# A change to a kernel

A Trainium2 kernel in Tile. Each change is traced through the code before it is run; then its result is given, and at the end why.

## The inputs

From the reference program:

~~~python
kernel_name = 'mk_perceiver_d1_seqx_r2_65d88d'
~~~

The reference program's inputs, by name, type and shape:

~~~text
x: float32 [1, 512, 512]
ctx_1024: float32 [1, 8192, 512]
L0_xattn_Wq: float32 [512, 1024]
L0_xattn_bq: float32 [1024]
L0_xattn_Wk: float32 [512, 1024]
L0_xattn_bk: float32 [1024]
L0_xattn_Wv: float32 [512, 1024]
L0_xattn_bv: float32 [1024]
L0_xattn_Wo: float32 [1024, 512]
L0_xattn_bo: float32 [512]
L0_attn_norm1_w: float32 [512]
L0_attn_norm2_w: float32 [512]
L0_attn_in_proj_w: float32 [2048, 512]
L0_attn_conv_w: float32 [1024, 1, 4]
L0_attn_conv_b: float32 [1024]
L0_attn_x_proj_w: float32 [64, 1024]
L0_attn_dt_proj_w: float32 [1024, 32]
L0_attn_dt_proj_b: float32 [1024]
L0_attn_A_log: float32 [1024, 16]
L0_attn_D: float32 [1024]
L0_attn_out_proj_w: float32 [512, 1024]
L0_attn_w1: float32 [2048, 512]
L0_attn_w3: float32 [2048, 512]
L0_attn_w2: float32 [512, 2048]
L0_ffn_router_w: float32 [16, 512]
L0_ffn_gate_up_w: float32 [16, 512, 1024]
L0_ffn_down_w: float32 [16, 512, 512]
L0_ffn_shared_gate_w: float32 [1024, 512]
L0_ffn_shared_up_w: float32 [1024, 512]
L0_ffn_shared_down_w: float32 [512, 1024]
~~~

## The kernel

This version passes the check below. Parts that the changes do not touch are left out, as marked.

~~~python
from contextlib import ExitStack
import concourse.bass as bass
import concourse.tile as tile
from concourse import mybir
from concourse.masks import make_identity
from concourse._compat import with_exitstack
F16 = mybir.dt.float16
F32 = mybir.dt.float32
AF = mybir.ActivationFunctionType
ALU = mybir.AluOpType
AX = mybir.AxisListType
PSUM = bass.MemoryType.PSUM
DRAM = bass.MemoryType.DRAM
P = 128
NQ = 512
DM = 512
NC4 = DM // P
NPAIR = 8
CH = 512
NCH = 8192 // CH
NT = CH // P
WS = 16.0
WF = 64.0
PSHIFT = 6.93
@with_exitstack
def perceiver_layer(ctx: ExitStack, tc: tile.TileContext, a: dict, out: bass.AP):
    nc = tc.nc
    const = ctx.enter_context(tc.tile_pool(name="const", bufs=1))
    scr = ctx.enter_context(tc.tile_pool(name="scr", bufs=1, space=DRAM))
    ident = const.tile([P, P], F32, name="ident")
    make_identity(nc, ident)
    x_sb = const.tile([P, 4, DM], F32, name="x_sb")
    nc.sync.dma_start(x_sb, a["x"])
    oT = const.tile([P, 2, NPAIR, NQ], F16, name="oT", tag="big16")
    oTh, oTl = oT[:, 0], oT[:, 1]
    ctx_d = [scr.tile([P, 2, NC4, CH], F16, name=f"ctx_d{c}") for c in range(NCH)]
    v_d = [
# ... lines 38 to 58 stand in the diff
        for i in range(4):
            nc.vector.bn_stats(st[:, i, :], src[:, i, :])
            nc.vector.bn_aggr(mv[:, i, :], st[:, i, :])
        return mv
    def layernorm(pool, dst, src, tag, eps=1e-5):
        mv = norm_stats(pool, src, tag)
        rs = pool.tile([P, 4], F32, name=f"rs_{tag}", tag="rs")
        nc.vector.tensor_scalar(rs, mv[:, :, 1], eps, None, ALU.add)
        nc.scalar.activation(rs, rs, AF.Sqrt)
        nc.vector.reciprocal(rs, rs)
        for i in range(4):
            nc.vector.tensor_scalar(
                dst[:, i, :], src[:, i, :], mv[:, i, 0:1], rs[:, i : i + 1], ALU.subtract, ALU.mult
            )
    def rmsnorm(pool, dst, src, tag, eps=1e-6):
        mv = norm_stats(pool, src, tag)
        ms = pool.tile([P, 4], F32, name=f"ms_{tag}", tag="ms")
        nc.vector.tensor_mul(ms, mv[:, :, 0], mv[:, :, 0])
        nc.vector.tensor_add(ms, ms, mv[:, :, 1])
        nc.vector.tensor_scalar(ms, ms, eps, None, ALU.add)
        nc.scalar.activation(ms, ms, AF.Sqrt)
        nc.vector.reciprocal(ms, ms)
        for i in range(4):
            nc.vector.tensor_scalar(dst[:, i, :], src[:, i, :], ms[:, i : i + 1], None, ALU.mult)
    def transpose_split(psp, tag, src, hi, lo, scale=None, full=None):
        for d in range(NC4):
            pt = psp.tile([P, NQ], F32, name=f"pt_{tag}", tag=tag)
            for i in range(4):
                nc.tensor.transpose(pt[:, i * P : (i + 1) * P], src[:, i, d * P : (d + 1) * P], ident)
            if scale is None:
                nc.scalar.copy(hi[:, d, :], pt)
                nc.vector.tensor_tensor(lo[:, d, :], pt, hi[:, d, :], ALU.subtract)
                if full is not None:
                    nc.scalar.copy(full[:, d, :], pt)
            else:
                sc = scale[:, d : d + 1]
                nc.scalar.activation(hi[:, d, :], pt, AF.Copy, scale=sc)
                nc.vector.scalar_tensor_tensor(lo[:, d, :], pt, sc, hi[:, d, :], ALU.mult, ALU.subtract)
    def split_dve(hi, lo, src):
        nc.vector.tensor_copy(hi, src)
        nc.vector.tensor_tensor(lo, src, hi, ALU.subtract)
    attn = ExitStack()
# ... lines 101 to 114 stand in the diff
        b = sb1.tile([P, 2, CH], F16, name=f"kb{i}")
        nc.gpsimd.memset(b[64:128], 0.0)
# ... lines 117 to 123 stand in the diff
    bq_sb = sb1.tile([P, NPAIR], F32, name="bq_sb")
    bk_sb = sb1.tile([P, NPAIR], F32, name="bk_sb")
    bv_sb = sb1.tile([P, NPAIR], F32, name="bv_sb")
    nc.sync.dma_start(bq_sb, a["bq"])
    nc.sync.dma_start(bk_sb, a["bk"])
    nc.sync.dma_start(bv_sb, a["bv"])
    nc.vector.tensor_scalar(bk_sb, bk_sb, WS, None, ALU.mult)
    def load_w(src, n, tag):
        st = sb2.tile([P, NC4, n], F32, name=f"wst_{tag}", tag="wst", bufs=1)
        nc.sync.dma_start(st, src)
        hi = sb2.tile([P, NC4, n], F16, name=f"wh_{tag}", tag=f"wh{tag}")
        lo = sb2.tile([P, NC4, n], F16, name=f"wl_{tag}", tag=f"wl{tag}")
        nc.scalar.activation(hi, st, AF.Copy, scale=WS)
        nc.vector.scalar_tensor_tensor(lo, st, WS, hi, ALU.mult, ALU.subtract)
        return hi, lo
    xTh = sb1.tile([P, NC4, NQ], F16, name="xTh")
    xTl = sb1.tile([P, NC4, NQ], F16, name="xTl")
    xn = sb2.tile([P, 4, DM], F32, name="xn", tag="runm", bufs=1)
    layernorm(sb1, xn, x_sb, "ln0")
    transpose_split(ps_j, "pj", xn, xTh, xTl)
    def mm3(ps, wh, wl, xh, xl, n, start=True, stop=True):
        for i in range(n):
            nc.tensor.matmul(ps, lhsT=wh(i), rhs=xh(i), start=start and i == 0, stop=False)
            nc.tensor.matmul(ps, lhsT=wh(i), rhs=xl(i), start=False, stop=False)
            nc.tensor.matmul(ps, lhsT=wl(i), rhs=xh(i), start=False, stop=stop and i == n - 1)
    def qproj(p):
        wh, wl = load_w(a["Wq"][p], P, "q")
        ps = ps_j.tile([P, NQ], F32, name=f"psq{p}", tag="pj")
        mm3(ps, lambda i: wh[:, i, :], lambda i: wl[:, i, :], lambda i: xTh[:, i, :], lambda i: xTl[:, i, :], NC4)
        q32 = sb2.tile([P, NQ], F32, name="q32", tag="t2k", bufs=2)
# ... lines 154 to 161 stand in the diff
            nc.sync.dma_start(qhh[64:128, hh, :], hl[s, 0, :])
            nc.sync.dma_start(qlm[0:64, hh, :], hl[s, 1, :])
        return qhh, qlm
# ... lines 165 to 171 stand in the diff
        nc.sync.dma_start(ctx_d[c], t)
        return t
    def ctx_load(c):
# ... lines 175 to 184 stand in the diff
        nc.vector.scalar_tensor_tensor(hl[:, 1, :], ps, bk, hl[:, 0, :], ALU.add, ALU.subtract)
        k = kpool.tile([P, 2, CH], F16, name="k")
        for hh in range(2):
# ... lines 188 to 226 stand in the diff
        nc.scalar.activation(r, pt[0:8, :], AF.Copy, bias=PSHIFT, scale=-1.0)
        for hh in range(2):
# ... lines 229 to 348 stand in the diff
    t1 = es.enter_context(tc.tile_pool(name="t1", bufs=1))
    wp = es.enter_context(tc.tile_pool(name="wp", bufs=3))
# ... lines 351 to 358 stand in the diff
    def accum(accs, xh, xl, w, n0, n, total):
        for j in range(n):
            k = n0 + j
            wh, wl = w[:, 0, j * 512 : j * 512 + 512], w[:, 1, j * 512 : j * 512 + 512]
            for i in range(4):
                sl = slice(i * P, (i + 1) * P)
                nc.tensor.matmul(accs[i], lhsT=xh(k)[:, sl], rhs=wh, start=k == 0, stop=False)
                nc.tensor.matmul(accs[i], lhsT=xh(k)[:, sl], rhs=wl, start=False, stop=False)
                nc.tensor.matmul(accs[i], lhsT=xl(k)[:, sl], rhs=wh, start=False, stop=k == total - 1)
    def block(ps, w, j, xh, xl):
        wr = w.rearrange("p x (b d m) -> p x b d m", b=2, d=NC4)
        mm3(ps, lambda i: wr[:, 0, j, i, :], lambda i: wr[:, 1, j, i, :], lambda i: xh[:, i, :], lambda i: xl[:, i, :], NC4)
    u_sb = t1.tile([P, 4, DM], F32, name="u_sb")
    hTh = t1.tile([P, NC4, NQ], F16, name="hTh")
    hTl = t1.tile([P, NC4, NQ], F16, name="hTl")
    h_sb = t1.tile([P, 4, DM], F32, name="h_sb")
    nw1 = t1.tile([P, NC4], F32, name="nw1")
    nw2 = t1.tile([P, NC4], F32, name="nw2")
    nc.sync.dma_start(nw1, a["nw1"])
    nc.sync.dma_start(nw2, a["nw2"])
    bo_bc = t1.tile([P, DM], F32, name="bo_bc")
    nc.sync.dma_start(bo_bc, a["bo"].to_broadcast((P, DM)))
    po = acc4("po")
    for i in range(4):
        w = piece("Wo", i)
        accum(po, lambda k: oTh[:, k, :], lambda k: oTl[:, k, :], w, 2 * i, 2, NPAIR)
    for i in range(4):
        nc.vector.scalar_tensor_tensor(x_sb[:, i, :], po[i], IW, x_sb[:, i, :], ALU.mult, ALU.add)
        nc.vector.tensor_add(x_sb[:, i, :], x_sb[:, i, :], bo_bc)
    layernorm(t1, u_sb, x_sb, "ln1")
    rmsnorm(t1, h_sb, u_sb, "rm1")
    transpose_split(psr, "pr", h_sb, hTh, hTl, scale=nw1)
    with tc.tile_pool(name="m1", bufs=1) as m1, tc.tile_pool(name="m2", bufs=2) as m2:
        cw = m1.tile([P, 8, 4], F32, name="cw")
        cb = m1.tile([P, 8], F32, name="cb")
        dtb = m1.tile([P, 8], F32, name="dtb")
        Dv = m1.tile([P, 8], F32, name="Dv")
        Av = m1.tile([P, 8, 16], F32, name="Av")
        for t, n in ((cw, "cw"), (cb, "cb"), (dtb, "dtb"), (Dv, "D"), (Av, "A")):
            nc.sync.dma_start(t, a[n])
        nc.scalar.activation(Av, Av, AF.Exp)
        nc.vector.tensor_scalar(Av, Av, -1.0, None, ALU.mult)
        xpf = m1.tile([P, 8, 64], F32, name="xpf")
        nc.sync.dma_start(xpf, a["xp"])
        xph = m1.tile([P, 8, 64], F16, name="xph")
        xpl = m1.tile([P, 8, 64], F16, name="xpl")
        nc.scalar.activation(xph, xpf, AF.Copy, scale=WF)
        nc.vector.scalar_tensor_tensor(xpl, xpf, WF, xph, ALU.mult, ALU.subtract)
        dtf = m1.tile([32, 1024], F32, name="dtf")
        nc.sync.dma_start(dtf, a["dtw"])
        dtw = m1.tile([P, 1024], F16, name="dtw")
        dtx = m1.tile([P, NQ], F16, name="dtx")
        nc.gpsimd.memset(dtw, 0.0)
        nc.gpsimd.memset(dtx, 0.0)
        nc.scalar.activation(dtw[0:32], dtf, AF.Copy, scale=WF)
        nc.vector.scalar_tensor_tensor(dtw[64:96], dtf, WF, dtw[0:32], ALU.mult, ALU.subtract)
        nc.scalar.copy(dtw[32:64], dtw[0:32])
        xin = const.tile([P, 8, NQ], F32, name="xin", tag="big16")
        yTh = m1.tile([P, 8, NQ], F16, name="yTh")
        yTl = m1.tile([P, 8, NQ], F16, name="yTl")
        for i in range(4):
            w = piece("inp", i)
            for j in range(2):
# ... lines 422 to 431 stand in the diff
                nc.scalar.activation(xin[:, eb, :], xc, AF.Silu, bias=cb[:, eb : eb + 1])
                split_dve(yTh[:, eb, :], yTl[:, eb, :], xin[:, eb, :])
        psd = psr.tile([64, NQ], F32, name="psd", tag="pr")
        mm3(psd, lambda i: xph[:, i, :], lambda i: xpl[:, i, :], lambda i: yTh[:, i, :], lambda i: yTl[:, i, :], 8)
        xd = m1.tile([64, NQ], F32, name="xd")
        nc.scalar.activation(xd, psd, AF.Copy, scale=IW)
        bc_d = scr.tile([32, NQ], F32, name="bc_d")
        nc.sync.dma_start(bc_d, xd[32:64])
        Bb = m1.tile([P, 16, NQ], F32, name="Bb")
        Cb = m1.tile([P, 16, NQ], F32, name="Cb")
        bc_f = bc_d.rearrange("(o n) t -> o (n t)", o=1)
        nc.sync.dma_start(Bb.rearrange("p n t -> p (n t)"), bc_f[:, 0 : 16 * NQ].to_broadcast((P, 16 * NQ)))
        nc.sync.dma_start(Cb.rearrange("p n t -> p (n t)"), bc_f[:, 16 * NQ :].to_broadcast((P, 16 * NQ)))
        nc.scalar.copy(dtx[0:32], xd[0:32])
        nc.vector.tensor_tensor(dtx[32:64], xd[0:32], dtx[0:32], ALU.subtract)
        nc.scalar.copy(dtx[64:96], dtx[0:32])
# ... lines 448 to 467 stand in the diff
                dA = m2.tile([P, 4, NQ], F32, name="dA")
                for n in range(4):
                    nc.scalar.activation(dA[:, n, :], dl, AF.Exp, scale=Av[:, b, 4 * q + n : 4 * q + n + 1])
                nc.gpsimd.memset(dA[:, :, 0:1], 0.0)
                hs = m2.tile([P, 4, NQ], F32, name="hs")
                nc.vector.tensor_tensor(
                    hs, Bb[:, 4 * q : 4 * q + 4, :], du.unsqueeze(1).to_broadcast((P, 4, NQ)), ALU.mult
                )
                hf = hs.rearrange("p n t -> p (n t)")
                nc.vector.tensor_tensor_scan(hf, dA.rearrange("p n t -> p (n t)"), hf, 0.0, ALU.mult, ALU.add)
# ... lines 478 to 490 stand in the diff
        px = acc4("px")
        for i in range(4):
            w = piece("outp", i)
            accum(px, lambda k: yTh[:, k, :], lambda k: yTl[:, k, :], w, 2 * i, 2, 8)
        for i in range(4):
            nc.vector.scalar_tensor_tensor(u_sb[:, i, :], px[i], IW, u_sb[:, i, :], ALU.mult, ALU.add)
    rmsnorm(t1, h_sb, u_sb, "rm2")
    transpose_split(psr, "pr", h_sb, hTh, hTl, scale=nw2)
    f2 = es.enter_context(tc.tile_pool(name="f2", bufs=2))
    def glu(pg, pu, gh, gl):
        s = f2.tile([P, NQ], F32, name="glus")
        nc.scalar.activation(s, pg, AF.Silu, scale=IW)
        nc.vector.scalar_tensor_tensor(s, pu, IW, s, ALU.mult, ALU.mult)
        nc.scalar.copy(gh, s)
        nc.vector.tensor_tensor(gl, s, gh, ALU.subtract)
    def ffn(accs, n, get, xh, xl, ng, total, w2):
        for i in range(n):
            (wa, ja), (wb, jb) = get(i)
            pg = psr.tile([P, NQ], F32, name="pg", tag="pr")
            block(pg, wa, ja, xh, xl)
            pu = psr.tile([P, NQ], F32, name="pu", tag="pr")
            block(pu, wb, jb, xh, xl)
            gh = f2.tile([P, NQ], F16, name="gh")
            gl = f2.tile([P, NQ], F16, name="gl")
            glu(pg, pu, gh, gl)
            wd, jd = w2(i)
            accum(accs, lambda k: gh, lambda k: gl, wd[:, :, jd * 512 : jd * 512 + 512], ng + i, 1, total)
    def cached(name):
        last = {}
        def get(i):
            if i // 2 not in last:
                last.clear()
                last[i // 2] = piece(name, i // 2)
            return last[i // 2], i % 2
        return get
    pm = acc4("pm")
    c1, c3, c2 = cached("w1"), cached("w3"), cached("w2")
    ffn(pm, 16, lambda i: (c1(i), c3(i)), hTh, hTl, 0, 16, c2)
    for i in range(4):
        nc.vector.tensor_add(x_sb[:, i, :], x_sb[:, i, :], u_sb[:, i, :])
        nc.vector.scalar_tensor_tensor(x_sb[:, i, :], pm[i], IW, x_sb[:, i, :], ALU.mult, ALU.add)
    layernorm(t1, h_sb, x_sb, "ln2")
    xfT = f2.tile([P, NC4, NQ], F32, name="xfT", bufs=1)
    transpose_split(psr, "pr", h_sb, hTh, hTl, full=xfT)
    rw = t1.tile([P, NC4, 16], F32, name="rw")
    nc.sync.dma_start(rw, a["rw"])
    io = t1.tile([P, 16], F32, name="io16")
    nc.gpsimd.iota(io, pattern=[[1, 16]], base=0, channel_multiplier=0, allow_small_or_imprecise_dtypes=True)
    wf = t1.tile([P, 4, 16], F32, name="wf")
    for i in range(4):
        pl = psr.tile([P, 16], F32, name="plg", tag="pr")
        for d in range(NC4):
            nc.tensor.matmul(pl, lhsT=xfT[:, d, i * P : (i + 1) * P], rhs=rw[:, d, :], start=d == 0, stop=d == 3)
        lg = f2.tile([P, 16], F32, name="lg")
        nc.vector.tensor_copy(lg, pl)
        mx = f2.tile([P, 8], F32, name="mx8")
        nc.vector.max(mx, lg)
        ix = f2.tile([P, 8], mybir.dt.uint32, name="ix8")
        nc.vector.max_index(ix, mx, lg)
        ixf = f2.tile([P, 8], F32, name="ixf")
        nc.vector.tensor_copy(ixf, ix)
        gt = f2.tile([P, 2], F32, name="gt")
        nc.scalar.activation(gt, mx[:, 0:2], AF.Sigmoid)
        nc.vector.tensor_scalar(wf[:, i, :], io, ixf[:, 0:1], gt[:, 0:1], ALU.is_equal, ALU.mult)
        w2t = f2.tile([P, 16], F32, name="w2t")
        nc.vector.tensor_scalar(w2t, io, ixf[:, 1:2], gt[:, 1:2], ALU.is_equal, ALU.mult)
        nc.vector.tensor_add(wf[:, i, :], wf[:, i, :], w2t)
    psh = acc4("psh")
    cg, cu, cd = cached("rsg"), cached("rsu"), cached("rsd")
    ffn(psh, 8, lambda i: (cg(i), cu(i)), hTh, hTl, 0, 8, cd)
    for i in range(4):
        nc.vector.scalar_tensor_tensor(x_sb[:, i, :], psh[i], IW, x_sb[:, i, :], ALU.mult, ALU.add)
    for e in range(16):
        pe = acc4(f"pe{e}")
        ce = {}
        def wgu(i):
            w = piece("gu", 4 * e + i)
            return (w, 0), (w, 1)
        def wdn(i):
            if i % 2 == 0:
                ce["w"] = piece("dn", 2 * e + i // 2)
            return ce["w"], i % 2
        ffn(pe, 4, wgu, hTh, hTl, 0, 4, wdn)
        for i in range(4):
            t = f2.tile([P, DM], F32, name="ye")
            nc.scalar.activation(t, pe[i], AF.Copy, scale=wf[:, i, e : e + 1])
            nc.vector.scalar_tensor_tensor(x_sb[:, i, :], t, IW, x_sb[:, i, :], ALU.mult, ALU.add)
    nc.sync.dma_start(out, x_sb)
    es.close()
_OUTS = [((P, 4, DM), "float32")]
def _arrange(i):
# ... lines 582 to 584 left out
    kt = lambda w, n: w.reshape(NC4, P, -1, n).transpose(2, 1, 0, 3)
    blk = lambda w: w.reshape(NC4, P, -1, P).transpose(1, 2, 0, 3).reshape(P, -1, 1024)
    row = lambda w: w.reshape(-1, P, DM).transpose(1, 0, 2).reshape(P, -1, 1024)
    gu = f("L0_ffn_gate_up_w").reshape(16, NC4, P, 2, 4, P).transpose(2, 0, 4, 3, 1, 5).reshape(P, -1, 1024)
    dn = f("L0_ffn_down_w").reshape(16, 4, P, DM).transpose(2, 0, 1, 3).reshape(P, -1, 1024)
    return {
        "x": f("x")[0].reshape(4, P, DM).transpose(1, 0, 2),
        "ctx": f("ctx_1024")[0].T.reshape(NC4, P, NCH, CH).transpose(2, 1, 0, 3),
        "Wq": kt(f("L0_xattn_Wq"), P),
        "Wk": kt(f("L0_xattn_Wk"), P),
        "Wv": kt(f("L0_xattn_Wv"), 256),
        "bq": col(f("L0_xattn_bq")),
        "bk": col(f("L0_xattn_bk")),
        "bv": col(f("L0_xattn_bv")),
        "bo": f("L0_xattn_bo").reshape(1, DM),
        "Wo": row(f("L0_xattn_Wo")),
        "nw1": col(f("L0_attn_norm1_w")),
        "nw2": col(f("L0_attn_norm2_w")),
        "inp": blk(f("L0_attn_in_proj_w").T),
        "cw": f("L0_attn_conv_w").reshape(8, P, 4).transpose(1, 0, 2),
        "cb": col(f("L0_attn_conv_b")),
        "xp": f("L0_attn_x_proj_w").T.reshape(8, P, 64).transpose(1, 0, 2),
# ... lines 607 to 610 left out
        "outp": row(f("L0_attn_out_proj_w").T),
        "w1": blk(f("L0_attn_w1").T),
        "w3": blk(f("L0_attn_w3").T),
        "w2": row(f("L0_attn_w2").T),
        "rw": f("L0_ffn_router_w").T.reshape(NC4, P, 16).transpose(1, 0, 2),
        "gu": gu,
        "dn": dn,
        "rsg": blk(f("L0_ffn_shared_gate_w").T),
        "rsu": blk(f("L0_ffn_shared_up_w").T),
        "rsd": row(f("L0_ffn_shared_down_w").T),
    }
def kernel(**inputs):
# ... lines 623 to 625 left out
    from concourse import mybir as _mybir
    from concourse.bass_utils import run_bass_kernel_spmd as _run
# ... lines 628 to 639 left out
~~~

## The check

Each version is built for the chip and then run in the instruction-level simulator with its race detector on. The run must end, and the outputs must be finite and agree with the reference within bounds. A version can fail by a data race, a semaphore race, a deadlock, NaN or inf, wrong values, a read of memory that it has not written, or a refusal by the build. The simulator fills memory that was never written with NaN and refuses most reads of bytes that still belong to an earlier tile. Tile gives a tile its slot at its first write; tiles of one tag take their slots in the order in which the code first writes them, while other ready work may be reordered; a deadlock over slots is found when the kernel is built. The race detector takes semaphore waits and drains, with what follows from them, as order. Queue order serves between TensorE's matmuls and transposes, except in the row-tile case below; on another engine it does not order a compute instruction's write after an earlier compute instruction's read, whatever the distance. It also counts as data races, when nothing orders them, two engines on one PSUM bank and 32-partition quadrant, reads included; two matmuls from different row tiles of one tiling mode into one bank and quadrant; and two Pool instructions in which different Q7 cores both read or both write the same 16 partitions, the cores being counted from each operand's start partition. A wait on an engine's compute instruction covers its earlier compute instructions. Most reads of SBUF or PSUM bytes last written under another tensor's name are refused, padding included.

## Change 1, to the kernel above

~~~diff
--- before.py
+++ after.py
@@ -38,21 +38,6 @@
         [scr.tile([P, NT, 4, 2, 64], F16, name=f"v_d{g}_{c}") for c in range(NCH)]
         for g in range(4)
     ]
-    def wscr(name, n):
-        return [scr.tile([P, 2, 1024], F16, name=f"{name}_{i}") for i in range(n)]
-    tail_w = {
-        "Wo": wscr("wo_d", 4),
-        "inp": wscr("inp_d", 8),
-        "outp": wscr("outp_d", 4),
-        "w1": wscr("w1_d", 8),
-        "w3": wscr("w3_d", 8),
-        "w2": wscr("w2_d", 8),
-        "rsg": wscr("rsg_d", 4),
-        "rsu": wscr("rsu_d", 4),
-        "rsd": wscr("rsd_d", 4),
-        "gu": wscr("gu_d", 64),
-        "dn": wscr("dn_d", 32),
-    }
     def norm_stats(pool, src, tag):
         st = pool.tile([P, 4, 6], F32, name=f"st_{tag}", tag="st")
         mv = pool.tile([P, 4, 2], F32, name=f"mv_{tag}", tag="mv")
@@ -101,14 +86,20 @@
     sb1 = attn.enter_context(tc.tile_pool(name="a1", bufs=1))
     sb2 = attn.enter_context(tc.tile_pool(name="a2", bufs=2))
     sb3 = attn.enter_context(tc.tile_pool(name="a3", bufs=3))
-    kpool = attn.enter_context(tc.tile_pool(name="kp", bufs=NCH + 3))
-    ps_s = attn.enter_context(tc.tile_pool(name="ps_s", bufs=2, space=PSUM))
+    kpool = attn.enter_context(tc.tile_pool(name="kp", bufs=NCH + 4))
+    ps_s = attn.enter_context(tc.tile_pool(name="ps_s", bufs=3, space=PSUM))
     ps_o = attn.enter_context(tc.tile_pool(name="ps_o", bufs=1, space=PSUM))
-    ps_j = attn.enter_context(tc.tile_pool(name="ps_j", bufs=3, space=PSUM))
+    ps_j = attn.enter_context(tc.tile_pool(name="ps_j", bufs=4, space=PSUM))
     onesblk = sb1.tile([P, 2, P], F32, name="onesblk")
     nc.gpsimd.memset(onesblk, 0.0)
     nc.gpsimd.memset(onesblk[:, 0, 0:64], 1.0)
     nc.gpsimd.memset(onesblk[:, 1, 64:128], 1.0)
+    ones16 = sb1.tile([P, 32], F16, name="ones16")
+    nc.gpsimd.memset(ones16, 1.0)
+    selblk = sb1.tile([P, P], F32, name="selblk")
+    nc.gpsimd.memset(selblk, 0.0)
+    for j in range(4):
+        nc.gpsimd.memset(selblk[32 * j : 32 * j + 1, (j // 2) * 64 : (j // 2) * 64 + 64], 1.0)
     NB = 3
     btiles = []
     for i in range(NB):
@@ -117,7 +108,7 @@
         nc.gpsimd.memset(b[64:65], WS * 8.0)
         btiles.append(b)
     qlms = []
-    for i in range(2):
+    for i in range(3):
         t = sb1.tile([P, 2, NQ], F16, name=f"qlm{i}")
         nc.gpsimd.memset(t[64:128], 0.0)
         qlms.append(t)
@@ -154,8 +145,8 @@
         nc.scalar.activation(q32, ps, AF.Identity, bias=bq_sb[:, p : p + 1], scale=1.0 / WS)
         hl = sb2.tile([P, 2, NQ], F16, name="qhl", tag="t2k", bufs=2)
         split_dve(hl[:, 0, :], hl[:, 1, :], q32)
-        qhh = sb2.tile([P, 2, NQ], F16, name="qhh")
-        qlm = qlms[p % 2]
+        qhh = sb2.tile([P, 2, NQ], F16, name="qhh", bufs=3)
+        qlm = qlms[p % 3]
         for hh in range(2):
             s = slice(hh * 64, hh * 64 + 64)
             nc.sync.dma_start(qhh[0:64, hh, :], hl[s, 0, :])
@@ -165,7 +156,7 @@
     def ctx_first(c):
         t = sb3.tile([P, 2, NC4, CH], F16, name="ctxc", tag="ctxc", bufs=2)
         for j in (0, 2):
-            f = sb2.tile([P, 2, CH], F32, name="cf", bufs=2)
+            f = sb2.tile([P, 2, CH], F32, name="cf", tag="p32", bufs=4)
             nc.sync.dma_start(f, a["ctx"][c][:, j : j + 2])
             nc.scalar.copy(t[:, 0, j : j + 2], f)
             nc.vector.tensor_tensor(t[:, 1, j : j + 2], f, t[:, 0, j : j + 2], ALU.subtract)
@@ -175,10 +166,15 @@
         t = sb3.tile([P, 2, NC4, CH], F16, name="ctxc", tag="ctxc", bufs=2)
         nc.sync.dma_start(t, ctx_d[c])
         return t
-    def kproj(p, c, ct, w):
+    def kproj_units(p, c, ct, w, ks):
         wh, wl = w
         ps = ps_j.tile([P, CH], F32, name="psk", tag="pj")
-        mm3(ps, lambda i: wh[:, i, :], lambda i: wl[:, i, :], lambda i: ct[:, 0, i, :], lambda i: ct[:, 1, i, :], NC4)
+        for i in range(NC4):
+            nc.tensor.matmul(ps, lhsT=wh[:, i, :], rhs=ct[:, 0, i, :], start=i == 0, stop=False)
+            nc.tensor.matmul(ps, lhsT=wh[:, i, :], rhs=ct[:, 1, i, :], start=False, stop=False)
+            nc.tensor.matmul(ps, lhsT=wl[:, i, :], rhs=ct[:, 0, i, :], start=False, stop=i == NC4 - 1)
+            if i < NC4 - 1:
+                yield 3
         hl = sb3.tile([P, 2, CH], F16, name="khl", bufs=2)
         bk = bk_sb[:, p : p + 1]
         nc.scalar.activation(hl[:, 0, :], ps, AF.Identity, bias=bk)
@@ -188,39 +184,49 @@
             s = slice(hh * 64, hh * 64 + 64)
             nc.sync.dma_start(k[0:64, hh, :], hl[s, 0, :])
             nc.sync.dma_start(k[64:128, hh, :], hl[s, 1, :])
-        return k
-    def vproj(g, c, ct, w):
+        ks[c] = k
+        yield 3
+    def vproj_units(g, c, ct, w, j):
         wh, wl = w
-        vs = sb3.tile([P, NT, 4, 2, 64], F16, name="vs", bufs=2)
-        for j in range(NT // 2):
-            ps = ps_j.tile([P, 2, 256], F32, name="psv", tag="pj")
-            for t in range(2):
-                sl = slice((2 * j + t) * P, (2 * j + t + 1) * P)
-                for i in range(NC4):
-                    nc.tensor.matmul(ps[:, t, :], lhsT=ct[:, 0, i, sl], rhs=wh[:, i, :], start=i == 0, stop=False)
-                    nc.tensor.matmul(ps[:, t, :], lhsT=ct[:, 0, i, sl], rhs=wl[:, i, :], start=False, stop=False)
-                    nc.tensor.matmul(ps[:, t, :], lhsT=ct[:, 1, i, sl], rhs=wh[:, i, :], start=False, stop=i == NC4 - 1)
-            pv = ps.rearrange("p t (h d) -> p t h d", d=64)
-            nc.scalar.copy(vs[:, 2 * j : 2 * j + 2, :, 0, :], pv)
-            nc.vector.tensor_tensor(
-                vs[:, 2 * j : 2 * j + 2, :, 1, :], pv, vs[:, 2 * j : 2 * j + 2, :, 0, :], ALU.subtract
-            )
-        nc.sync.dma_start(v_d[g][c], vs)
-    def smax(p, c, qhh, k, runm):
+        vs = sb3.tile([P, 2, 4, 2, 64], F16, name="vs", bufs=2)
+        ps = ps_j.tile([P, 2, 256], F32, name="psv", tag="pj")
+        for t in range(2):
+            sl = slice((2 * j + t) * P, (2 * j + t + 1) * P)
+            for i in range(NC4):
+                nc.tensor.matmul(ps[:, t, :], lhsT=ct[:, 0, i, sl], rhs=wh[:, i, :], start=i == 0, stop=False)
+                nc.tensor.matmul(ps[:, t, :], lhsT=ct[:, 0, i, sl], rhs=wl[:, i, :], start=False, stop=False)
+                nc.tensor.matmul(ps[:, t, :], lhsT=ct[:, 1, i, sl], rhs=wh[:, i, :], start=False, stop=i == NC4 - 1)
+                if i == 1 or (i == 3 and t == 0):
+                    yield 3
+        pv = ps.rearrange("p t (h d) -> p t h d", d=64)
+        nc.scalar.copy(vs[:, :, :, 0, :], pv)
+        nc.vector.tensor_tensor(vs[:, :, :, 1, :], pv, vs[:, :, :, 0, :], ALU.subtract)
+        nc.sync.dma_start(v_d[g][c][:, 2 * j : 2 * j + 2], vs)
+        yield 3
+    def smax_units(p, c, qhh, ks, runm):
+        k = ks[c]
         for hh in range(2):
             sf = sb3.tile([P, 4, CH], F16, name="sf", bufs=2)
             for qt in range(4):
                 ps = ps_j.tile([P, CH], F32, name="psx", tag="pj")
                 nc.tensor.matmul(ps, lhsT=qhh[:, hh, qt * P : (qt + 1) * P], rhs=k[:, hh, :], start=True, stop=True)
                 nc.scalar.activation(sf[:, qt, :], ps, AF.Copy, scale=1.0 / (8.0 * WS))
+                if qt < 3:
+                    yield 1
             r = runm[:, hh * 4 : hh * 4 + 4, :]
             if c == 0:
                 nc.vector.tensor_copy(r, sf)
             else:
                 nc.vector.tensor_tensor(r, r, sf, ALU.max)
-    def maxrow(p, runm, qlm):
+            yield 1
+    def maxrow_units(p, runm, qlm):
         m = sb2.tile([P, 8], F32, name="mx")
-        nc.vector.tensor_reduce(m, runm, axis=AX.X, op=ALU.max)
+        for hh in range(2):
+            r = runm[:, hh * 4 : hh * 4 + 4, :]
+            for w in (256, 128):
+                nc.vector.tensor_tensor(r[:, :, 0:w], r[:, :, 0:w], r[:, :, w : 2 * w], ALU.max)
+            nc.vector.tensor_reduce(m[:, hh * 4 : hh * 4 + 4], r[:, :, 0:128], axis=AX.X, op=ALU.max)
+        yield 0
         pt = ps_j.tile([P, P], F32, name="ptm", tag="pj")
         nc.tensor.transpose(pt[0:8, :], m, ident)
         r = sb2.tile([8, P], F16, name="mrow")
@@ -229,120 +235,202 @@
             nc.sync.dma_start(
                 qlm[64:65, hh, :].rearrange("o (a b) -> o a b", b=P), r[hh * 4 : hh * 4 + 4, :]
             )
+        state[p]["ready"] = True
+        yield 0
     bcount = [0]
-    def main_chunk(p, c, k, qhh, qlm, po, accs):
+    def main_load(p, c, ks):
         g, pp = p // 2, p % 2
         b = btiles[bcount[0] % NB]
         bcount[0] += 1
-        nc.sync.dma_start(b[0:64], k[0:64])
-        v = sb3.tile([P, NT, 2, 2, 64], F16, name="v")
+        nc.sync.dma_start(b[0:64], ks[c][0:64])
+        v = sb3.tile([P, NT, 2, 2, 64], F16, name="v", bufs=3)
         nc.sync.dma_start(v, v_d[g][c][:, :, 2 * pp : 2 * pp + 2])
-        for t in range(NT):
-            sl = slice(t * P, (t + 1) * P)
-            ps = ps_s.tile([P, 2, NQ], F32, name="pss")
-            for hh in range(2):
-                nc.tensor.matmul(ps[:, hh, :], lhsT=k[:, hh, sl], rhs=qhh[:, hh, :], start=True, stop=False)
-                nc.tensor.matmul(ps[:, hh, :], lhsT=b[:, hh, sl], rhs=qlm[:, hh, :], start=False, stop=True)
-            p32 = sb2.tile([P, 2, NQ], F32, name="p32")
-            ph = sb3.tile([P, 2, NQ], F16, name="ph")
-            pl = sb3.tile([P, 2, NQ], F16, name="pl")
-            sc = 1.0 / (8.0 * WS)
-            nc.scalar.activation(p32, ps, AF.Exp, scale=sc)
-            nc.scalar.activation(ph, ps, AF.Exp, scale=sc)
-            nc.vector.tensor_tensor(pl, p32, ph, ALU.subtract)
-            n = c * NT + t
-            eng, acc = (nc.gpsimd, accs[1]) if n % 3 == 2 else (nc.vector, accs[0])
-            if n == 0 or n == 2:
+        return b, v
+    def scores(n, st):
+        c, t = (n % NSTEP) // NT, n % NT
+        b, v = st["bv"][c]
+        k, qhh, qlm = st["ks"][c], st["q"][0], st["q"][1]
+        sl = slice(t * P, (t + 1) * P)
+        pss = []
+        for hh in range(2):
+            if n >= (NPAIR - 1) * NSTEP + 4 and hh:
+                ps = ps_j.tile([P, NQ], F32, name="psl2", tag="pj")
+            else:
+                ps = ps_s.tile([P, NQ], F32, name="pss")
+            pss.append(ps)
+            nc.tensor.matmul(ps, lhsT=k[:, hh, sl], rhs=qhh[:, hh, :], start=True, stop=False)
+            nc.tensor.matmul(ps, lhsT=b[:, hh, sl], rhs=qlm[:, hh, :], start=False, stop=True)
+        p32 = sb2.tile([P, 2, NQ], F32, name="p32", tag="p32", bufs=4)
+        ph = sb3.tile([P, 2, NQ], F16, name="ph", bufs=4)
+        pl = sb3.tile([P, 2, NQ], F16, name="pl", bufs=4)
+        sc = 1.0 / (8.0 * WS)
+        light = n >= (NPAIR - 1) * NSTEP
+        cast = light and n % 4 == 0
+        for hh in range(2):
+            nc.scalar.activation(p32[:, hh], pss[hh], AF.Exp, scale=sc)
+            if not cast:
+                nc.scalar.activation(ph[:, hh], pss[hh], AF.Exp, scale=sc)
+        if cast:
+            nc.vector.tensor_copy(ph, p32)
+        nc.vector.tensor_tensor(pl, p32, ph, ALU.subtract)
+        m = n % NSTEP
+        if not light:
+            eng, acc = (nc.gpsimd, st["acc"][1]) if m % 3 == 2 else (nc.vector, st["acc"][0])
+            if m == 0 or m == 2:
                 eng.tensor_copy(acc, p32)
             else:
                 eng.tensor_tensor(acc, acc, p32, ALU.add)
-            first, last = n == 0, n == NCH * NT - 1
-            for x, (vv, pv) in enumerate(((0, ph), (1, ph), (0, pl))):
-                for hh in range(2):
-                    nc.tensor.matmul(
-                        po[hh * 64 : hh * 64 + 64, :],
-                        lhsT=v[:, t, hh, vv, :],
-                        rhs=pv[:, hh, :],
-                        start=first and x == 0,
-                        stop=last and x == 2,
-                    )
+        return v, t, ph, pl
+    def av(n, st, x):
+        v, t, ph, pl = x
+        m = n % NSTEP
+        for x, (vv, pv) in enumerate(((0, ph), (1, ph), (0, pl))):
+            for hh in range(2):
+                nc.tensor.matmul(
+                    st["po"][hh * 64 : hh * 64 + 64, :],
+                    lhsT=v[:, t, hh, vv, :],
+                    rhs=pv[:, hh, :],
+                    start=m == 0 and x == 0,
+                    stop=m == NSTEP - 1 and x == 2,
+                )
+        if "l4" in st:
+            for j, mv in enumerate((ph[:, 0], pl[:, 0], ph[:, 1], pl[:, 1])):
+                nc.tensor.matmul(
+                    st["l4"][32 * j : 32 * j + 32, :],
+                    lhsT=ones16,
+                    rhs=mv,
+                    start=m == 0,
+                    stop=m == NSTEP - 1,
+                )
+    def main_end_l4(p, po, l4):
+        oc = sb2.tile([P, NQ], F32, name="oc", tag="t2k", bufs=2)
+        nc.vector.tensor_scalar(oc, po, 1.0 / WS, None, ALU.mult)
+        lsb = sb2.tile([P, NQ], F32, name="lsb", tag="t2k", bufs=2)
+        nc.scalar.copy(lsb, l4)
+        pl = ps_j.tile([P, NQ], F32, name="psl", tag="pj")
+        nc.tensor.matmul(pl, lhsT=selblk, rhs=lsb, start=True, stop=True)
+        rl = sb2.tile([P, NQ], F32, name="rl", tag="t2k", bufs=2)
+        nc.vector.reciprocal(rl, pl)
+        nc.vector.tensor_tensor(oc, oc, rl, ALU.mult)
+        nc.vector.tensor_scalar(oc, oc, bv_sb[:, p : p + 1], None, ALU.add)
+        split_dve(oTh[:, p, :], oTl[:, p, :], oc)
     def main_end(p, po, accs):
+        oc = sb2.tile([P, NQ], F32, name="oc", tag="t2k", bufs=2)
+        nc.vector.tensor_scalar(oc, po, 1.0 / WS, None, ALU.mult)
         nc.vector.tensor_tensor(accs[0], accs[0], accs[1], ALU.add)
+        yield
         pl = ps_j.tile([P, NQ], F32, name="psl", tag="pj")
         for hh in range(2):
             nc.tensor.matmul(pl, lhsT=onesblk[:, hh, :], rhs=accs[0][:, hh, :], start=hh == 0, stop=hh == 1)
         rl = sb2.tile([P, NQ], F32, name="rl", tag="t2k", bufs=2)
         nc.vector.reciprocal(rl, pl)
-        o32 = sb2.tile([P, NQ], F32, name="o32", tag="t2k", bufs=2)
-        nc.vector.scalar_tensor_tensor(o32, po, 1.0 / WS, rl, ALU.mult, ALU.mult)
-        nc.vector.tensor_scalar(o32, o32, bv_sb[:, p : p + 1], None, ALU.add)
-        split_dve(oTh[:, p, :], oTl[:, p, :], o32)
-    pieces = []
-    for name, n in (
-        ("Wo", 4), ("inp", 8), ("outp", 4), ("w1", 8), ("w3", 8), ("w2", 8),
-        ("rsg", 4), ("rsu", 4), ("rsd", 4), ("gu", 64), ("dn", 32),
-    ):
-        for i in range(n):
-            pieces.append((name, i))
-    pieces = iter(pieces)
-    def prep_piece():
-        nx = next(pieces, None)
-        if nx is None:
-            return
-        name, i = nx
-        for j in range(2):
-            sl = slice(j * 512, j * 512 + 512)
-            st = sb2.tile([P, 512], F32, name="pst", bufs=2)
-            nc.sync.dma_start(st, a[name][:, i, sl])
-            nc.gpsimd.tensor_scalar(st, st, WF, 0.0, ALU.mult, ALU.add)
-            hl = sb2.tile([P, 2, 512], F16, name="phl", bufs=2)
-            nc.gpsimd.tensor_copy(hl[:, 0, :], st)
-            nc.gpsimd.tensor_tensor(hl[:, 1, :], st, hl[:, 0, :], ALU.subtract)
-            nc.sync.dma_start(tail_w[name][i][:, :, sl], hl)
-    wk = load_w(a["Wk"][0], P, "k")
-    wv = load_w(a["Wv"][0], 256, "v")
-    q = qproj(0)
-    ks = []
-    runm = sb2.tile([P, 8, CH], F16, name="runm", bufs=1)
-    for c in range(NCH):
-        ct = ctx_first(c)
-        k = kproj(0, c, ct, wk)
-        vproj(0, c, ct, wv)
-        smax(0, c, q[0], k, runm)
-        ks.append(k)
-    maxrow(0, runm, q[1])
-    for p in range(NPAIR):
-        nxt = p + 1 < NPAIR
-        if nxt:
-            wk = load_w(a["Wk"][p + 1], P, "k")
-            nq = qproj(p + 1)
-            nks = []
-            runm = sb2.tile([P, 8, CH], F16, name="runm", bufs=1)
-            g = p // 2 + 1
-            if g < 4 and p % 2 == 0:
+        nc.vector.tensor_tensor(oc, oc, rl, ALU.mult)
+        nc.vector.tensor_scalar(oc, oc, bv_sb[:, p : p + 1], None, ALU.add)
+        split_dve(oTh[:, p, :], oTl[:, p, :], oc)
+        yield
+    NSTEP = NCH * NT
+    state = [dict() for _ in range(NPAIR)]
+    LEAD = 2
+    CELL = 32
+    def filler():
+        wv = mr = None
+        side = []
+        def pump(k):
+            for _ in range(k):
+                while side:
+                    u = next(side[0], None)
+                    if u is None:
+                        side.pop(0)
+                        continue
+                    if u:
+                        yield u
+                        break
+        def flush():
+            while side:
+                for u in side.pop(0):
+                    yield u
+        nct = ctx_first(0)
+        for p in range(NPAIR):
+            st = state[p]
+            g, j = p // 2, p % 2
+            wk = load_w(a["Wk"][p], P, "k")
+            if j == 0:
                 wv = load_w(a["Wv"][g], 256, "v")
-        po = ps_o.tile([P, NQ], F32, name="po")
-        accs = [sb2.tile([P, 2, NQ], F32, name=f"acc{i}", bufs=1) for i in range(2)]
-        for c in range(NCH):
-            main_chunk(p, c, ks[c], q[0], q[1], po, accs)
-            prep_piece()
-            if nxt:
-                ct = ctx_load(c)
-                k = kproj(p + 1, c, ct, wk)
-                smax(p + 1, c, nq[0], k, runm)
-                nks.append(k)
-                if g < 4 and (c % 2) == (p % 2):
-                    vproj(g, c, ct, wv)
-            else:
-                for _ in range(3):
-                    prep_piece()
-        main_end(p, po, accs)
-        if nxt:
-            maxrow(p + 1, runm, nq[1])
-            ks, q = nks, nq
+            st["q"] = qproj(p)
+            st["ks"] = [None] * NCH
+            runm = sb2.tile([P, 8, CH], F16, name="runm", tag="runm", bufs=1)
+            for c in range(NCH):
+                ct = nct
+                nxt = p * NCH + c + 1
+                if nxt < NPAIR * NCH:
+                    nct = ctx_first(nxt) if nxt < NCH else ctx_load(nxt % NCH)
+                for gen in (kproj_units(p, c, ct, wk, st["ks"]), vproj_units(g, c, ct, wv, j)):
+                    for u in gen:
+                        yield u
+                        yield from pump(1)
+                    if mr is not None and c == 1:
+                        for u in mr:
+                            yield u
+                        mr = None
+                st["vdone"] = c
+                yield from flush()
+                if p and c == 0:
+                    mr = maxrow_units(p - 1, prevm, state[p - 1]["q"][1])
+                    yield next(mr)
+                side.append(smax_units(p, c, st["q"][0], st["ks"], runm))
+            prevm = runm
+        yield from flush()
+        for u in maxrow_units(p, runm, st["q"][1]):
+            yield u
+    PE = {mybir.EngineType.PE}
+    fill = filler()
+    done = [0.0]
+    def advance(cells):
+        while done[0] < cells * CELL:
+            u = next(fill, None)
+            if u is None:
+                done[0] = float("inf")
+                return
+            done[0] += u
+    with tc.manual_schedule(engines=PE):
+        advance(NCH + LEAD)
+        pend = []
+        for n in range(NPAIR * NSTEP):
+            p, m = n // NSTEP, n % NSTEP
+            st = state[p]
+            if m == 0:
+                assert st.get("ready")
+                st["po"] = ps_o.tile([P, NQ], F32, name="po")
+                if p == NPAIR - 1:
+                    st["l4"] = ps_j.tile([P, NQ], F32, name="l4", tag="pj")
+                else:
+                    st["acc"] = [sb2.tile([P, 2, NQ], F32, name=f"acc{i}", bufs=2 - i) for i in range(2)]
+                st["bv"] = {}
+            if m % NT == 0:
+                c = m // NT
+                for cc in (0, 1) if c == 0 else (c + 1,):
+                    if cc < NCH:
+                        assert state[2 * (p // 2) + 1]["vdone"] >= cc
+                        st["bv"][cc] = main_load(p, cc, st["ks"])
+            cur = scores(n, st)
+            tgt = lambda f: (p + 1) * NCH + LEAD + (m + f) / NT
+            advance(tgt(0.5))
+            lag = 2 if p == NPAIR - 1 and m > 2 else 1
+            while len(pend) >= lag:
+                av(*pend.pop(0))
+                if m == 0:
+                    ender = main_end(p - 1, state[p - 1]["po"], state[p - 1]["acc"])
+                    next(ender)
+                if m == 3 and p:
+                    next(ender)
+            advance(tgt(1.0))
+            pend.append((n, st, cur))
+        for x in pend:
+            av(*x)
+        main_end_l4(NPAIR - 1, st["po"], st["l4"])
     attn.close()
-    tail(tc, a, out, tail_w, const, scr, ident, x_sb, oTh, oTl, layernorm, rmsnorm, transpose_split, mm3, split_dve)
-def tail(tc, a, out, tail_w, const, scr, ident, x_sb, oTh, oTl, layernorm, rmsnorm, transpose_split, mm3, split_dve):
+    tail(tc, a, out, const, scr, ident, x_sb, oTh, oTl, layernorm, rmsnorm, transpose_split, mm3, split_dve)
+def tail(tc, a, out, const, scr, ident, x_sb, oTh, oTl, layernorm, rmsnorm, transpose_split, mm3, split_dve):
     nc = tc.nc
     IW = 1.0 / WF
     es = ExitStack()
@@ -351,8 +439,11 @@
     ps4 = es.enter_context(tc.tile_pool(name="ps4", bufs=1, space=PSUM))
     psr = es.enter_context(tc.tile_pool(name="psr", bufs=4, space=PSUM))
     def piece(name, i):
+        f = wp.tile([P, 1024], F32, name="wpf", tag="wpf", bufs=2)
+        nc.sync.dma_start(f, a[name][:, i, :])
         w = wp.tile([P, 2, 1024], F16, name="wpc", tag="wpc")
-        nc.sync.dma_start(w, tail_w[name][i])
+        nc.scalar.activation(w[:, 0], f, AF.Copy, scale=WF)
+        nc.vector.scalar_tensor_tensor(w[:, 1], f, WF, w[:, 0], ALU.mult, ALU.subtract)
         return w
     def acc4(tag):
         return [ps4.tile([P, DM], F32, name=f"{tag}{i}", tag=f"acc{i}") for i in range(4)]
@@ -422,10 +513,10 @@
                 eb = 2 * i + j
                 ps = psr.tile([P, NQ], F32, name="pxz", tag="pr")
                 block(ps, w, j, hTh, hTl)
-                xp = m2.tile([P, NQ + 3], F32, name="xp", tag="w2k", bufs=7)
+                xp = m2.tile([P, NQ + 3], F32, name="xp", tag="w2k", bufs=5)
                 nc.vector.memset(xp[:, 0:3], 0.0)
                 nc.scalar.activation(xp[:, 3:], ps, AF.Copy, scale=IW)
-                xc = m2.tile([P, NQ], F32, name="xc", tag="w2k", bufs=7)
+                xc = m2.tile([P, NQ], F32, name="xc", tag="w2k", bufs=5)
                 nc.vector.tensor_scalar(xc, xp[:, 0:NQ], cw[:, eb, 0:1], None, ALU.mult)
                 for q in range(1, 4):
                     nc.vector.scalar_tensor_tensor(xc, xp[:, q : q + NQ], cw[:, eb, q : q + 1], xc, ALU.mult, ALU.add)
@@ -448,20 +539,20 @@
         for b in range(8):
             pd = psr.tile([P, NQ], F32, name="pd", tag="pr")
             nc.tensor.matmul(pd, lhsT=dtw[:, b * P : (b + 1) * P], rhs=dtx, start=True, stop=True)
-            pre = m2.tile([P, NQ], F32, name="pre", tag="w2k", bufs=7)
+            pre = m2.tile([P, NQ], F32, name="pre", tag="w2k", bufs=5)
             nc.scalar.activation(pre, pd, AF.Identity, bias=dtb[:, b : b + 1], scale=IW)
-            ex = m2.tile([P, NQ], F32, name="ex", tag="w2k", bufs=7)
+            ex = m2.tile([P, NQ], F32, name="ex", tag="w2k", bufs=5)
             nc.scalar.activation(ex, pre, AF.Abs)
             nc.scalar.activation(ex, ex, AF.Exp, scale=-1.0)
-            u1 = m2.tile([P, NQ], F32, name="u1", tag="w2k", bufs=7)
+            u1 = m2.tile([P, NQ], F32, name="u1", tag="w2k", bufs=5)
             nc.vector.tensor_scalar(u1, ex, 1.0, None, ALU.add)
-            lg = m2.tile([P, NQ], F32, name="lgu", tag="w2k", bufs=7)
+            lg = m2.tile([P, NQ], F32, name="lgu", tag="w2k", bufs=5)
             nc.scalar.activation(lg, u1, AF.Ln)
             nc.vector.scalar_tensor_tensor(ex, u1, -1.0, ex, ALU.add, ALU.subtract)
             nc.vector.tensor_sub(lg, lg, ex)
-            dl = m2.tile([P, NQ], F32, name="dl", tag="w2k", bufs=7)
+            dl = m2.tile([P, NQ], F32, name="dl", tag="w2k", bufs=5)
             nc.vector.scalar_tensor_tensor(dl, pre, 0.0, lg, ALU.max, ALU.add)
-            du = m2.tile([P, NQ], F32, name="du", tag="w2k", bufs=7)
+            du = m2.tile([P, NQ], F32, name="du", tag="w2k", bufs=5)
             nc.vector.tensor_mul(du, dl, xin[:, b, :])
             py = psr.tile([P, NQ], F32, name="py", tag="pr")
             for q in range(4):
@@ -478,13 +569,13 @@
                 nc.vector.tensor_mul(hs, hs, Cb[:, 4 * q : 4 * q + 4, :])
                 for n in range(4):
                     nc.tensor.matmul(py, lhsT=ident, rhs=hs[:, n, :], start=q == 0 and n == 0, stop=q == 3 and n == 3)
-            y = m2.tile([P, NQ], F32, name="y", tag="w2k", bufs=7)
+            y = m2.tile([P, NQ], F32, name="y", tag="w2k", bufs=5)
             nc.vector.scalar_tensor_tensor(y, xin[:, b, :], Dv[:, b : b + 1], py, ALU.mult, ALU.add)
             if b % 2 == 0:
                 wz = piece("inp", 4 + b // 2)
             pz = psr.tile([P, NQ], F32, name="pz", tag="pr")
             block(pz, wz, b % 2, hTh, hTl)
-            zs = m2.tile([P, NQ], F32, name="zs", tag="w2k", bufs=7)
+            zs = m2.tile([P, NQ], F32, name="zs", tag="w2k", bufs=5)
             nc.scalar.activation(zs, pz, AF.Silu, scale=IW)
             nc.vector.tensor_mul(y, y, zs)
             split_dve(yTh[:, b, :], yTl[:, b, :], y)
~~~

### Trace

1. The diff, hunk by hunk.
 - `wscr`/`tail_w` DRAM scratch goes.
 - Pools: `kp` 19→20, `ps_s` 2 (two-bank tiles) →3 (one-bank tiles), `ps_j` 3→4; new `ones16` and `selblk`; `qlms` 2→3; `qhh` 3 buffers.
 - `cf` joins tag `p32` with 4 buffers.
 - `kproj`, `vproj`, `smax`, `maxrow` become generators; `vs` is halved; `maxrow` folds `runm` in place.
 - `main_chunk` is split into `main_load`, `scores`, `av`; the last pair sums its denominators in `l4` in PSUM.
 - `main_end` becomes a two-yield generator; `main_end_l4` is new.
 - The driver is new: `filler`, `advance`, `pend`, `lag`, under `manual_schedule(engines=PE)`.
 - Tail: `piece` loads fp32 into `wpf` and splits it on ScalarE and VectorE; `w2k` 7→5.

2. PSUM: `ps_s` 3 + `ps_o` 1 + `ps_j` 4 = 8 banks, which is all eight. Each tile is [P, 512] fp32 = 2 KiB. It fits.

3. SBUF in the attention phase, bytes per partition.
 - const: 512+8192+16384 = 25088.
 - a1: 1024+64+512+6144+6144+96+8192+160 = 22336.
 - a2: wst 4096, weights 16384, runm 8192, t2k 4096, qhh 6144, p32 16384, mx/mrow 576, acc 12288 = 68160.
 - a3: ctxc 16384, khl 4096, vs 4096, sf 8192, v 6144, ph and pl 16384 = 55296.
 - kp: 40960.
 The sum is 211840, against 208 KiB = 212992 (the Trainium skill's SBUF page, given there as approximate). It fits by about 1,000.

4. SBUF in the tail: const 25088, t1 27456, wp 12288+8192 = 20480, m1 95968, m2 5·2080+32768 = 43168. The sum is 212160, which fits by several hundred bytes. With five `w2k` slots: `pre, ex, u1, lg, dl` fill them; `du` takes `pre`'s after `dl` is written; `y` and `zs` take those of `ex` and `u1`. Every release precedes in code the write that needs it. No cycle.

5. Units per cell: kproj 12, vproj 12, smax 8, so 32 = `CELL`; cell 0 has only 24. `advance(18)` runs to 576. Cell 17 ends at 32·17+24 = 568, so the generator resumes and sets `state[1]["vdone"] = 1`. `maxrow` of pair 0 finishes inside cell 17 (`c == 1`), so `ready` holds. At p=0, m=4 the assert needs `vdone >= 2`; cell 18 ends at 600 and `tgt(1.0)` at m=3 is 608. At p=6, m=56 it needs 15: cell 127 ends at 4088 and the target is 4096. All asserts hold.

6. Do slots cycle under a fixed PE order?
 - `kp`: tile X reuses X-20. During chunk c of pair p, tiles up to about 16p+c+19 are written, and tile 16p+c-1 has been read already. Closed.
 - `v`, 3 slots: the pending `av` holds one and the loads hold c and c+1. Three.
 - `btiles`, 3: the load for c+1 overwrites c-2, whose scores are issued.
 - `po`, one slot: the next `po` is first written at m=1, after `oc` read the old one at m=0.
 - `acc1`, one slot: rewritten at m=2, after the add at m=0.
 - `runm`: `next(mr)` reduces the old tile before `smax_units(p, 0)` is appended.
 - `l4` holds one `pj` slot during pair 7, leaving three; `psl2` is freed by its exps, and slots come from a free pool.
 - `main_end_l4`: `rl` needs `lsb`'s slot, which is free after the matmul that `reciprocal(rl, pl)` waits for anyway.
 No cycle appears.

7. `l4`: four outputs at partitions 32j of one bank, each with its own `start`. The Trainium skill's PSUM page has `first_mm` clear bits per bank and quadrant, so the groups do not clear one another. All 128 rows are written before `nc.scalar.copy(lsb, l4)`. `selblk` sums rows 0 and 32 for head 0, and 64 and 96 for head 1. Correct.

8. `selblk` memsets: the first starts at partition 0, later ones at 32, 64 and 96, so by start partition a different Q7 core may write the same partition. The Trainium skill's GPSIMD page says program order does not order the cores. Tile tracks WAW and places the semaphores; whether it does so here is not settled by printed lines. A small risk remains.

9. Who writes each pair's `oTh[:, p, :]`? Pairs 0 to 6 rely on the second half of `main_end`, which ends with `split_dve(oTh[:, p, :], oTl[:, p, :], oc)` and runs only on a second `next(ender)`. Pair 7 uses `main_end_l4`. Both `next` calls stand inside `while len(pend) >= lag:`, at the indentation of `av(*pend.pop(0))`.
 - p=1, m=0: pend has 1 and lag is 1, so the body runs and the first `next` is made. m=3: pend has 1 and lag is 1, so the body runs and `if m == 3 and p: next(ender)` finishes pair 0.
 - A middle trip, p=4: the same, finishing pair 3.
 - p=7: `lag = 2 if p == NPAIR - 1 and m > 2 else 1`. At m=0, 1 and 2 lag is 1; each trip pops one and appends one. Entering m=3, pend holds exactly 1 and lag is now 2. `1 >= 2` is false, so the body is skipped and no `next(ender)` is made. At m=4 pend holds 2 and the body runs, but `m == 3` is false.

10. Does anything else resume that generator? After the loop come only `av(*x)` for the rest and `main_end_l4(NPAIR - 1, ...)`. `ender` for pair 6 stays suspended at its first yield. So `oT[:, 0, 6]` and `oT[:, 1, 6]` are never written.

11. Are they read? The tail's `accum(po, lambda k: oTh[:, k, :], ..., w, 2 * i, 2, NPAIR)` at i=3 reads k=6 and 7 as `lhsT`. `oT` lies in the const pool, opened first, and its slot holds nothing earlier; `xin` of the same tag is written later. Those bytes carry the simulator's NaN fill, and every row of `po` takes them in. Nothing in the build's space or slot accounting stops this, since the tile itself has other writers.

12. Tail `piece`: `f` is loaded, then read by ScalarE and VectorE, both legal SBUF operands; `a[name][:, i, :]` is [P, 1024]. Three live `wpc` pieces match three slots. No fault.

13. Weighing: step 9's omission is certain on every schedule, because it is plain Python control flow. Step 8 is only possible. The first consequence should be the matmul reading never-written `oTh[:, 6, :]`; if the simulator lets the read through, NaN in `po` and in the output follows. The forecast is a read of unwritten memory, with NaN as the neighbouring reading.

Verdict before the run: it reads memory that it has not written, or goes out of bounds (chance of passing: 4 in 100).

### Result

The version read memory that it had not written, or went out of bounds.

~~~text
RuntimeError: Attempt to read data for sbuf tensor oT_67 (id: 8) accessed memory that's uninitialized
~~~

## Trying a fix

Steps 9 and 10 found this. The unwritten bytes of `oT_67` are pair 6's `oTh` and `oTl` slices, since `if m == 3 and p:` is nested under the `lag` loop. The repair must resume `ender` at m=3 whatever `pend` holds; dedenting that branch does so and keeps lag 2.

~~~diff
--- before.py
+++ after.py
@@ -422,6 +422,6 @@
                     ender = main_end(p - 1, state[p - 1]["po"], state[p - 1]["acc"])
                     next(ender)
-                if m == 3 and p:
-                    next(ender)
+            if m == 3 and p:
+                next(ender)
             advance(tgt(1.0))
             pend.append((n, st, cur))
~~~

Each pair from 1 to 7 now resumes `ender` once at m=3, so pairs 0 to 6 all reach `split_dve`. For pairs 1 to 6 the order is unchanged. In pair 7, `psl` joins `l4` in `ps_j` before any `psl2` exists, so four slots suffice; no space is added. What remains is a fault that the early stop hid, such as values in the tail. A pass is likely. Chance of passing: 83 in 100.

The patched version passed the check.

The run confirms the forecast pass and reported no fault behind the first; it was not made on a chip. The patch cures the fault: pair 6's second half now runs, and it adds no order for pairs 1 to 6. It gives up no part of the change, the lag of 2 included. `if m == 0:` stays nested, which serves while lag is 1 there. The pass does not prove the `selblk` memsets safe on a chip.

## Why change 1 failed

The deciding rule is in the message and the stated check: bytes must be written before they are read. `oT` as a whole had other writers, so building it and giving it a slot could not show the missing slice. The message names no reader; likely it is the `Wo` `accum` at i = 3, which takes k = 6.

Before the change the kernel called `main_end(p, po, accs)` outright for every pair, so no condition on a queue stood between a pair and its `split_dve`. By the code a chip would be harmed too: leftover bytes would enter the output projection in place of pair 6's attention (not run).

The trace in hindsight. Step 9 decided it, with the count of `pend` at m = 3 of pair 7; steps 10 and 11 carried it to the `Wo` read. Recounted, 211840 and 212160 bytes, the 32 units per cell, and 568, 600, 4088 and 4096 hold. Step 2's "Each tile is [P, 512] fp32" is not exact: `ptm` is `[P, P]`, in a one-bank slot of tag `pj`, and the count of eight banks stands.

Step 4's choice of slots for `du`, `y` and `zs` is a guess at the allocator. Step 8 left the `selblk` memsets open. The patched version keeps them as they were and passed, which settles the doubt for the checker only. The message settles step 13's choice between an unwritten read and NaN.

To carry over. When work is deferred to a generator that a loop resumes, and the loop's condition changes with a lag, count the queue at the trip where the lag changes and confirm that every generator reaches its last write.
